# Transformer block with token selection, two attention passes and routed feed-forward

A Trainium2 kernel in raw Bass, and a series of changes to it. Each change is traced through the code, then its result is given.

Setup blocks load the weights by DMA from the sync engine, while the gpsimd and vector engines build masks and split the projection into bf16 parts. A loop over the eight batch entries scores 750 tokens, ranks them and scatters their rows in sorted order to DRAM. Each call of `one_round` then runs, as `with_a` and `with_b` say, `pass_a` (feature-based attention and routing) and `pass_b` (exponential attention and feed-forward), whose per-engine programs `weave` merges by their yielded step numbers. `pass_a` uses PSUM ring 3 (banks 6 and 7), `pass_b` uses banks 0 to 5, and near-fp32 scores come from stacked bf16 parts multiplied in one matmul. Counting semaphores order the engines within a round, and all-engine barriers separate the setup stages and clear the counts.

## The inputs

The reference program's inputs, by name, type and shape:

~~~text
x: float32 [8, 750, 192]
L0_tok_w: float32 [192, 1]
L0_tok_b: float32 [1]
L0_attn_Wq: float32 [192, 192]
L0_attn_Wk: float32 [192, 192]
L0_attn_Wv: float32 [192, 192]
L0_attn_Wo: float32 [192, 192]
L0_attn_proj: float32 [64, 16]
L0_ffn_w_router: float32 [4, 192]
L0_ffn_gamma1: float32 [192]
L0_ffn_beta1: float32 [192]
L0_ffn_w1: float32 [1344, 192]
L0_ffn_b1: float32 [1344]
L0_ffn_w2: float32 [384, 960]
L0_ffn_b2: float32 [384]
~~~

## The kernel

This version passes the check below. Parts that the changes do not touch are left out, as marked.

~~~python
from contextlib import ExitStack
import concourse.bass as bass
from concourse import mybir
F32 = mybir.dt.float32
BF16 = mybir.dt.bfloat16
U32 = mybir.dt.uint32
ALU = mybir.AluOpType
ACT = mybir.ActivationFunctionType
AX = mybir.AxisListType
RMAX = bass.bass_isa.ReduceOp.max
B, N, C = 8, 750, 192
SP_P, SP_T = 125, 6
K = int(round(N * 0.7))
TP, TT = 105, 5
W2C = 263
KP = 2 * W2C
H, DH, M = 12, 16, 64
CH = 96
NPART = 3
PART_A = (0, 0, 0, 1, 1, 2, 1)
PART_B = (0, 1, 2, 0, 1, 0, 2)
BLOCKS = len(PART_A)
SK = BLOCKS * DH
ONES_FROM = 96
E = 4
CAP = int(0.5 * K)
HID = 4 * C
FC1 = HID + 3 * C
BANDS = ((0, 24), (24, 48), (48, 96), (96, 192))
TINY = -(2.0 ** -126)
GH = 4
NG = H // GH
PAIRW = 2 * M
JOBS_A = (
    ["xT", "xT4", "q0", "q1", "k0", "k1", "v", "v4", "ss"] + [f"mq{t}" for t in range(TT)]
    + [f"mk{t}" for t in range(TT)] + ["shift"] + [f"fk{t}" for t in range(TT)] + [f"fq{p}" for p in range(H // 2)]
    + ["ctx", "ctxT"] + [f"nd{g}" for g in range(NG)] + [f"ndT{t}" for t in range(TT)] + ["aT", "aT4", "wo", "wo4"]
)
EARLY_B = ["yT", "yT4", "Q0", "Q1", "K0", "K1", "V", "V4"] + [f"g{f}" for f in range(HID // 128)]
LATE_B = [f"NdT{t}" for t in range(TT)] + ["AT", "AT4"] + [f"z{t}" for t in range(TT)]
PLAN = {name: (3, i + 1) for i, name in enumerate(JOBS_A)}
PLAN |= {name: (i % 3, i // 3 + 1) for i, name in enumerate(EARLY_B + LATE_B)}
S1_BANK, S2_BANK, PV_BANK = 0, 2, 4
NS = 20 * NG
OFF = 28
PV_LAG = 2
ROWS_AT = (24, 44, 64)
PRE = len(EARLY_B)
ATT = PRE + NS + OFF + PV_LAG + 1
AT = {"xT": 3, "xT4": 4, "q0": 6, "q1": 8, "k0": 10, "k1": 12, "v": 14, "v4": 15, "ss": 17, "top": 32, "shift": 34,
# ... lines 51 to 54 left out
def weave(*programs):
    due = [next(p, None) for p in programs]
    while any(d is not None for d in due):
        i = min((d, i) for i, d in enumerate(due) if d is not None)[1]
        due[i] = next(programs[i], None)
def rows_item(g):
    return 2 * min(ROWS_AT[g] + 1, NS) + g
def tower(nc, x, tok_w, tok_b, wq, wk, wv, wo, projT, wr, gamma, beta, w1T, b1, w2T, b2, out):
    ctx = ExitStack()
    with ctx:
        def sb(name, shape, dt=F32):
            return ctx.enter_context(nc.sbuf_tensor(name, shape, dt))
        def sem(name):
            return ctx.enter_context(nc.semaphore(name))
        ps = ctx.enter_context(nc.psum_tensor("ps", [128, 8, 512], F32))
        sorted_x = nc.dram_tensor("sorted_x", [B * N, C], F32).ap()
        score_row = nc.dram_tensor("score_row", [1, N], F32).ap()
        prob_row = nc.dram_tensor("prob_row", [1, K * E], F32).ap()
        part_d = [nc.dram_tensor(f"part_d{i}", [NPART, C, KP], BF16).ap() for i in range(4)]
# ... lines 74 to 79 left out
        w2h_s = sb("w2h_s", [128, HID // 128, C])
        w2a_s = sb("w2a_s", [CH, 2, C])
        b2_s = sb("b2_s", [TP, C])
        gamma_s = sb("gamma_s", [TP, C])
        beta_s = sb("beta_s", [TP, C])
        wr_s = sb("wr_s", [TP, E, C])
        pj = sb("pj", [DH, M])
        pj_r = sb("pj_r", [DH, 2, M])
        pj_b = sb("pj_b", [DH, NPART, M], BF16)
        proj_k = sb("proj_k", [SK + NPART, M], BF16)
        tie = sb("tie", [TP, TT, K], BF16)
        s = {}
        for name in ("setup", "ones", "w_in", "w_half", "pj_out", "chain_p", "chain_v", "x_in", "score", "score_out", "row_in",
                     "rank"):
            s[name] = sem("s_" + name)
        once = [s[n] for n in s]
        scattered = sem("scattered")
        with nc.sbuf_tensor("w2h_in", [128, HID // 128, 2 * C], F32) as w2h_in, \
                nc.sbuf_tensor("w2a_in", [CH, 2, 2 * C], F32) as w2a_in, \
                nc.sbuf_tensor("b2_in", [TP, 2 * C], F32) as b2_in, \
                nc.Block() as block:
            n_weights = 18
            @block.sync
            def _(sp):
                def load(dst, src):
                    sp.dma_start(dst, src).then_inc(s["w_in"], 16)
                load(pj[:, :], projT)
                for dst, src in ((wq_s, wq), (wk_s, wk), (wv_s, wv), (wo_s, wo)):
                    load(dst[:, :, :], src.rearrange("(k p) n -> p k n", k=2))
                load(w1_s[0:CH, :, :], w1T.rearrange("(k p) n -> p k n", k=2))
                load(w1_s[CH:CH + 1, 1, :], b1)
                load(w2h_in[:, :, :], w2T[0:HID, :].rearrange("(k p) n -> p k n", p=128))
                load(w2a_in[:, :, :], w2T[HID:, :].rearrange("(k p) n -> p k n", k=2))
                load(b2_in[:, :], b2.to_broadcast([TP, 2 * C]))
                load(gamma_s[:, :], gamma.to_broadcast([TP, C]))
                load(beta_s[:, :], beta.to_broadcast([TP, C]))
                for e in range(E):
                    load(wr_s[:, e, :], wr[e:e + 1, :].to_broadcast([TP, C]))
                sp.wait_ge(s["ones"], 1)
                sp.wait_ge(s["setup"], 1)
                for i, part in enumerate(PART_B):
                    sp.dma_start(proj_k[DH * i:DH * (i + 1), :], pj_b[:, part, :]).then_inc(s["pj_out"], 16)
                sp.wait_ge(s["pj_out"], 16 * len(PART_B))
                sp.wait_ge(s["w_in"], 16 * 16)
            @block.gpsimd
            def _(pool):
                n = 0
                def link(ins):
                    nonlocal n
                    n += 1
                    ins.then_inc(s["chain_p"], 1)
                    pool.wait_ge(s["chain_p"], n)
                link(pool.memset(ident[:, :], 0.0))
                link(pool.affine_select(out=ident[:, :], in_=ident[:, :], compare_op=ALU.not_equal, fill=1.0,
# ... lines 134 to 136 left out
                link(pool.affine_select(out=head_of[:, :, :], in_=head_of[:, :, :], compare_op=ALU.is_ge, fill=0.0,
                                        base=0, pattern=[[CH, 2], [-DH, H]], channel_multiplier=1))
                link(pool.affine_select(out=head_of[:, :, :], in_=head_of[:, :, :], compare_op=ALU.is_ge, fill=0.0,
                                        base=DH - 1, pattern=[[-CH, 2], [DH, H]], channel_multiplier=-1))
                link(pool.memset(neg_half[:, :], -0.5))
                link(pool.memset(tie[:, :, :], TINY))
                link(pool.affine_select(out=tie[:, :, :], in_=tie[:, :, :], compare_op=ALU.is_gt, fill=0.0,
                                        base=0, pattern=[[1, TT], [-1, K]], channel_multiplier=TT))
            @block.vector
            def _(dve):
                n = 0
                def link(ins):
                    nonlocal n
                    n += 1
                    ins.then_inc(s["chain_v"], 1)
                    dve.wait_ge(s["chain_v"], n)
                dve.memset(proj_k[ONES_FROM:, :], 1.0).then_inc(s["ones"], 1)
                dve.wait_ge(s["w_in"], 16 * 16)
                link(dve.tensor_copy(pj_b[:, 0, :], pj[:, :]))
                link(dve.tensor_tensor(pj_r[:, 0, :], pj[:, :], pj_b[:, 0, :], ALU.subtract))
                link(dve.tensor_copy(pj_b[:, 1, :], pj_r[:, 0, :]))
                dve.tensor_tensor(pj_b[:, 2, :], pj_r[:, 0, :], pj_b[:, 1, :], ALU.subtract).then_inc(s["setup"], 1)
                link(dve.tensor_tensor(w2h_s[:, :, :], w2h_in[:, :, 0:C], w2h_in[:, :, C:], ALU.add))
                link(dve.tensor_tensor(w2a_s[:, :, :], w2a_in[:, :, 0:C], w2a_in[:, :, C:], ALU.add))
                link(dve.tensor_tensor(b2_s[:, :], b2_in[:, 0:C], b2_in[:, C:], ALU.add))
        nc.all_engine_barrier()
        nc.all_engine_barrier(sems_to_clear=range(once[0].num, once[-1].num + 1))
        with ExitStack() as inner:
            def sbi(name, shape, dt=F32):
                return inner.enter_context(nc.sbuf_tensor(name, shape, dt))
# ... lines 167 to 169 left out
            prod = sbi("prod", [SP_P, C])
            score = sbi("score", [SP_P, SP_T])
            score_b = sbi("score_b", [SP_P, SP_T])
            row = sbi("row", [SP_P, N])
# ... lines 174 to 178 left out
            with nc.Block() as block:
                @block.sync
                def _(sp):
                    sp.dma_start(tw[:, :], tok_w.to_broadcast([SP_P, C])).then_inc(s["w_in"], 16)
                    sp.dma_start(tb[:, :], tok_b.to_broadcast([SP_P, 1])).then_inc(s["w_in"], 16)
                    sp.wait_ge(s["w_in"], 32)
                @block.vector
                def _(dve):
                    dve.memset(base[:, :], 0.0).then_inc(s["chain_v"], 1)
                    dve.wait_ge(s["chain_v"], 1)
                @block.gpsimd
                def _(pool):
                    pool.memset(tie_s[:, :, :], TINY).then_inc(s["chain_p"], 1)
                    pool.wait_ge(s["chain_p"], 1)
                    pool.affine_select(out=tie_s[:, :, :], in_=tie_s[:, :, :], compare_op=ALU.is_gt, fill=0.0,
                                       base=0, pattern=[[1, SP_T], [-1, N]],
                                       channel_multiplier=SP_T).then_inc(s["chain_p"], 1)
                    pool.wait_ge(s["chain_p"], 2)
            nc.all_engine_barrier(sems_to_clear=range(once[0].num, once[-1].num + 1))
            with nc.Fori(0, B) as b:
                with nc.Block() as block:
                    @block.sync
                    def _(sp):
                        sp.dma_start(xs[:, :, :], x[b].rearrange("(p t) d -> p t d", t=SP_T)).then_inc(s["x_in"], 16)
                        sp.wait_ge(s["score"], 1)
                        sp.dma_start(score_row.rearrange("a (p t) -> (a p) t", t=SP_T),
                                     score_b[:, :]).then_inc(s["score_out"], 16)
                        sp.wait_ge(s["score_out"], 16)
                        sp.dma_start(row[:, :], score_row.to_broadcast([SP_P, N])).then_inc(s["row_in"], 16)
                    @block.vector
                    def _(dve):
                        n = 0
                        def link(ins):
                            nonlocal n
                            n += 1
                            ins.then_inc(s["chain_v"], 1)
                            dve.wait_ge(s["chain_v"], n)
                        dve.wait_ge(s["x_in"], 16)
                        for t in range(SP_T):
                            link(dve.tensor_tensor_reduce(prod[:, :], xs[:, t, :], tw[:, :], 1.0, 0.0, ALU.mult,
                                                          ALU.add, score[:, t:t + 1]))
                        dve.tensor_scalar(score_b[:, :], score[:, :], tb[:, 0:1], None,
                                          ALU.add).then_inc(s["score"], 1)
                        dve.wait_ge(s["score"], 1)
                        dve.wait_ge(s["row_in"], 16)
                        for t in range(SP_T):
                            link(dve.scalar_tensor_tensor(out=above[:, :], in0=row[:, :], scalar=score_b[:, t:t + 1],
# ... lines 226 to 232 left out
                    def _(pool):
                        pool.wait_ge(s["rank"], 1)
                        for t in range(SP_T):
                            pool.indirect_dma_start(sorted_x, bass.IndirectOffsetOnAxis(ap=target[:, t:t + 1], axis=0),
                                                    xs[:, t, :], None).then_inc(scattered, 16)
                        pool.wait_ge(scattered, b * (16 * SP_T) + 16 * SP_T)
# ... lines 239 to 244 left out
        xn = sb("xn", [TP, TT, C])
        xT = sb("xT", [CH, 2, KP])
        work = sb("work", [128, 10 * KP])
        left = [work[0:CH, 2 * KP * i:2 * KP * (i + 1)].rearrange("p (g c) -> p g c", g=2) for i in range(2)]
        part = [work[0:CH, (4 + 3 * i) * KP:(7 + 3 * i) * KP].bitcast(BF16).rearrange(
            "p (k g c) -> p k g c", k=NPART, g=2) for i in range(2)]
        fq = work[:, 0:H // 2 * KP].rearrange("p (h c) -> p h c", c=KP)
        pq = sb("pq", [SK + NPART, H, KP], BF16)
        pk = sb("pk", [SK + NPART, H, KP], BF16)
        vp = sb("vp", [TP, TT, H, 2 * DH])
        squares = sb("squares", [TP, 2, TT, H])
        top = sb("top", [TP, 2, TT, H])
        top_k = sb("top_k", [TP, 2, H])
        shift = sb("shift", [TP, 2, TT, H])
        sh_l = sb("sh_l", [TP, 2, TT, H])
        sh_p = sb("sh_p", [TP, TT, 2, NPART, H], BF16)
        sh_row = sb("sh_row", [2 * NPART * H, KP], BF16)
        fk_nd = sb("fk_nd", [128, TT * H * M])
        sq = fk_nd[0:CH, 0:4 * KP].rearrange("p (i g c) -> p i g c", i=2, g=2)
        prow = fk_nd[0:TP, 0:K * E].rearrange("p (k e) -> p k e", e=E)
        fk = fk_nd[0:TP, :].rearrange("p (t f) -> p t f", t=TT)
        nd = fk_nd[:, 0:NG * KP].rearrange("p (g c) -> p g c", g=NG)
        cT = sb("cT", [128, NG, PAIRW])
        ctx_d = sb("ctx_d", [128, NG, 128])
# ... lines 269 to 276 left out
        above2 = unread[:, :].bitcast(BF16)[:, 0:K]
        rank2 = sb("rank2", [TP, TT, E])
        chosen = sb("chosen", [TP, E, TT])
        gate = sb("gate", [TP, E, TT])
        h1, at, y, aT = tok, xn, xn, xT
        yT_nd = sb("yT_nd", [128, NG, KP])
        yT = yT_nd[0:CH + 1, 0:2, :]
        ndb = yT_nd
        gT_w = sb("gT_w", [128, H // 2 * KP])
        gT = gT_w[:, :].rearrange("p (f c) -> p f c", c=KP)
        left_b = gT_w[0:CH, 0:2 * KP].rearrange("p (g c) -> p g c", g=2)
        part_b = gT_w[0:CH, 2 * KP:5 * KP].bitcast(BF16).rearrange("p (k g c) -> p k g c", k=NPART, g=2)
        sa = sb("sa", [SK + NPART, H, KP], BF16)
        sk = sb("sk", [SK + NPART, H, KP], BF16)
        va = sb("va", [TP, TT, H, 2 * DH])
        pT = sb("pT", [TP, 2, GH, KP])
        mxh = sb("mxh", [TP, H, TT, 2])
        neg = sb("neg", [TP, 2, TT, GH])
        neg_p = sb("neg_p", [TP, NG, TT, NPART, GH], BF16)
        rows = sb("rows", [NPART * GH, NG, KP], BF16)
        late = sa[0:TP, :, :].rearrange("p h c -> p (h c)").bitcast(F32)
        atb = late[:, 0:TT * C].rearrange("p (t c) -> p t c", t=TT)
        aTb = late[0:CH, TT * C:TT * C + 2 * KP].rearrange("p (g c) -> p g c", g=2)
        base_b = sb("base_b", [TP, TT, C])
        gate_b = sb("gate_b", [TP, E, TT])
        z = atb
        names = ("tok_in var1 var2 var3 rstd1 rstd2 rstd3 xn sq mid lo scr stack top top_all shift_parts shift_in eps_k "
                 "eps_q u y gamma beta logits exps prob prob_out prob_in ym chain "
                 "kept hi_b left_b mid_b lo_b scr_b stack_b ones neg_parts neg_in s1_ready s1_free s2_ready s2_free "
                 "p_used pv_free gated res stored").split()
        q = {n: sem("q_" + n) for n in names}
        ready = [sem(f"q_ps_ready{i}") for i in range(4)]
        free = [sem(f"q_ps_free{i}") for i in range(4)]
        every = range(q[names[0]].num, free[-1].num + 1)
        def bank(name):
            return 2 * PLAN[name][0]
        def filled(eng, name):
            eng.wait_ge(ready[PLAN[name][0]], PLAN[name][1])
        def taken(eng, name):
            eng.wait_ge(free[PLAN[name][0]], PLAN[name][1])
        def taken_all(eng, some):
            for name in some:
                taken(eng, name)
        def takes(ins, name):
            ins.then_inc(free[PLAN[name][0]], 1)
        def cols(t):
            return slice(t * TP, (t + 1) * TP)
        def halves(name, m=CH):
            return ps[0:m, bank(name):bank(name) + 2, 0:W2C]
        def wide(name):
            return ps[0:TP, bank(name):bank(name) + 2, :].rearrange("p a c -> p (a c)")[:, 0:H * M]
        def tile_of(name, name4, t):
            k = bank(name) if t < TT - 1 else bank(name4)
            return ps[0:TP, k + t // 2 % 2, C * (t % 2):C * (t % 2 + 1)]
        def split2(ap):
            return ap.rearrange("p (a c) -> p a c", a=2)
        with nc.Block() as block:
            @block.vector
            def _(dve):
                dve.memset(vp[:, :, :, DH:], 1.0).then_inc(q["chain"], 1)
                dve.memset(va[:, :, :, DH:], 1.0).then_inc(q["chain"], 1)
                dve.memset(sh_row[:, :], 0.0).then_inc(q["chain"], 1)
                dve.memset(rows[:, :, :], 0.0).then_inc(q["chain"], 1)
                dve.memset(sk[ONES_FROM:, :, :], 1.0).then_inc(q["chain"], 1)
                dve.memset(xT[:, :, K:], 0.0).then_inc(q["chain"], 1)
                dve.memset(ctx_d[:, :, :], 0.0).then_inc(q["chain"], 1)
                dve.wait_ge(q["chain"], 7)
        nc.all_engine_barrier(sems_to_clear=every)
        def one_round(a, b, with_a, with_b):
            with nc.Block() as block:
                def run(programs_a, programs_b):
                    weave(*([programs_a()] if with_a else []), *([programs_b()] if with_b else []))
                @block.sync
                def _(sp):
                    def spread(src, low, low_n, dram, out_sem, out_n, dst, order, in_sem):
                        sp.wait_ge(q[low], low_n)
                        for k in range(NPART):
                            sp.dma_start(dram[k].rearrange("(g p) c -> p g c", g=2),
                                         src[:, k, :, :]).then_inc(q[out_sem], 16)
                        sp.wait_ge(q[out_sem], 16 * NPART * out_n)
                        for i, k in enumerate(order):
                            sp.dma_start(dst[DH * i:DH * (i + 1), :, :],
                                         dram[k].rearrange("(h d) c -> d h c", d=DH)).then_inc(q[in_sem], 16)
                    def pass_a():
                        yield 0
# ... lines 362 to 365 left out
                        yield AT["k0"]
                        spread(part[0], "lo", 2, part_d[0], "scr", 1, pq, PART_A, "stack")
                        yield AT["v"]
                        spread(part[1], "lo", 4, part_d[1], "scr", 2, pk, PART_A, "stack")
                        yield AT["shift"]
                        taken(sp, "shift")
                        for i, dst in enumerate((pq, pk)):
                            for k in range(NPART):
                                r = (i * NPART + k) * H
                                sp.dma_start(dst[SK + k:SK + k + 1, :, :],
                                             sh_row[r:r + H, :]).then_inc(q["shift_in"], 16)
                        yield AT["prob"]
# ... lines 378 to 383 left out
                    def pass_b():
                        yield 4
                        spread(part_b, "lo_b", 2, part_d[2], "scr_b", 1, sa, PART_A, "stack_b")
                        yield 6
                        spread(part_b, "lo_b", 4, part_d[3], "scr_b", 2, sk, PART_B, "stack_b")
                        for g in range(NG):
                            yield PRE + ROWS_AT[g]
# ... lines 391 to 401 left out
                def _(pe):
                    def begin(name):
                        r, n = PLAN[name]
                        if n > 1:
                            pe.wait_ge(free[r], n - 1)
                        return 2 * r
                    def end(ins, name):
                        ins.then_inc(ready[PLAN[name][0]], 1)
                    def turn(name, src, more=0):
                        k = begin(name)
                        for t in ([TT - 1] if name.endswith("4") else range(TT - 1)):
                            for g in range(2):
                                m = CH + (more if g else 0)
                                ins = pe.transpose(ps[0:m, k + g, cols(t % (TT - 1))], src[:, t, CH * g:CH * g + m],
                                                   ident[0:TP, 0:TP])
                        end(ins, name)
                    def project(name, w, c0, m, src, more=0):
                        k = begin(name)
                        for i in range(2):
                            for g in range(2):
                                kk = CH + (more if g else 0)
                                ins = pe.matmul(ps[0:m, k + i, 0:W2C], w[0:kk, g, c0:c0 + m],
                                                src[0:kk, g, W2C * i:W2C * (i + 1)], start=(g == 0), stop=(g == 1))
                        end(ins, name)
                    def project_rows(name, w, c0, src, more=0):
                        begin(name)
                        for t in ([TT - 1] if name.endswith("4") else range(TT - 1)):
                            for g in range(2):
                                kk = CH + (more if g else 0)
                                ins = pe.matmul(tile_of(name, name, t), src[0:kk, g, cols(t)], w[0:kk, g, c0:c0 + C],
                                                start=(g == 0), stop=(g == 1))
                        end(ins, name)
                    def turn_nd(name, t, src):
                        k = begin(name)
                        for g in range(NG):
                            ins = pe.transpose(ps[0:TP, k, 128 * g:128 * (g + 1)], src[:, g, cols(t)], ident[:, :])
                        end(ins, name)
                    def features(name, src, depth, t):
                        k = begin(name)
                        for h in range(H):
                            ins = pe.matmul(ps[0:TP, k + h // 8, M * (h % 8):M * (h % 8 + 1)],
                                            src[0:depth, h, cols(t)], proj_k[0:depth, :], start=True, stop=True)
                        end(ins, name)
                    def pass_a():
# ... lines 446 to 460 left out
                        pe.wait_ge(q["sq"], 4)
                        for i in range(2):
                            for t in range(TT):
                                for g in range(2):
                                    ins = pe.matmul(ps[0:TP, k, (i * TT + t) * H:(i * TT + t + 1) * H],
                                                    sq[:, i, g, cols(t)], head_of[:, g, :],
                                                    start=(g == 0), stop=(g == 1))
                        end(ins, "ss")
                        for i, (src, pre) in enumerate(((pq, "mq"), (pk, "mk"))):
                            for t in range(TT):
                                yield AT[f"{pre}{t}"]
                                if t == 0:
                                    pe.wait_ge(q["stack"], 16 * BLOCKS * (i + 1))
                                features(f"{pre}{t}", src, SK, t)
                        yield AT["shift"]
                        k = begin("shift")
                        pe.wait_ge(q["shift_parts"], 1)
                        for t in range(TT):
                            ins = pe.transpose(ps[0:2 * NPART * H, k, :].bitcast(BF16)[:, 106 * t:106 * t + TP],
                                               sh_p[:, t, :, :, :].rearrange("p i k h -> p (i k h)"),
                                               ident_b[0:TP, 0:TP])
                        end(ins, "shift")
                        for t in range(TT):
                            yield AT[f"fk{t}"]
                            if t == 0:
                                pe.wait_ge(q["shift_in"], 16 * 2 * NPART)
                            features(f"fk{t}", pk, SK + NPART, t)
                        for p in range(H // 2):
                            yield AT[f"fq{p}"]
                            k = begin(f"fq{p}")
                            for i in range(2):
                                for j in range(2):
                                    ins = pe.matmul(ps[M * j:M * (j + 1), k + i, 0:W2C], proj_k[:, :],
                                                    pq[:, 2 * p + j, W2C * i:W2C * (i + 1)], start=True, stop=True)
                            end(ins, f"fq{p}")
# ... lines 496 to 541 left out
                    def first(i):
                        nonlocal item
                        h, t = GH * (i // 20) + i % GH, i % 20 // GH
                        for half in range(2):
                            if item >= 2:
                                pe.wait_ge(q["s1_free"], item - 1)
                            n = W2C - half
                            pe.matmul(ps[0:TP, S1_BANK + item % 2, 0:n], sa[0:SK, h, cols(t)],
                                      sk[0:SK, h, W2C * half:W2C * half + n],
                                      start=True, stop=True).then_inc(q["s1_ready"], 1)
                            item += 1
                    def first_rows(g):
                        nonlocal item
                        assert item == rows_item(g)
                        pe.wait_ge(q["s1_free"], item - 1)
                        pe.wait_ge(q["neg_parts"], g + 1)
                        for t in range(TT):
                            ins = pe.transpose(
                                ps[0:NPART * GH, S1_BANK + item % 2, :].bitcast(BF16)[:, 106 * t:106 * t + TP],
                                neg_p[:, g, t, :, :].rearrange("p k h -> p (k h)"), ident_b[0:TP, 0:TP])
                        ins.then_inc(q["s1_ready"], 1)
                        item += 1
                    def second(i):
                        h, t = GH * (i // 20) + i % GH, i % 20 // GH
                        if i % 20 == 0:
                            pe.wait_ge(q["neg_in"], 16 * NPART * (i // 20 + 1))
                        for half in range(2):
                            if i:
                                pe.wait_ge(q["s2_free"], 2 * i + half - 1)
                            pe.matmul(ps[0:TP, S2_BANK + half, 0:W2C], sk[:, h, cols(t)],
                                      sa[:, h, W2C * half:W2C * (half + 1)],
                                      start=True, stop=True).then_inc(q["s2_ready"], 1)
                    def weigh(n):
                        g, t = n // TT, n % TT
                        pe.wait_ge(q["s2_free"], 2 * GH * (n + 1))
                        if t == 0 and g:
                            pe.wait_ge(q["pv_free"], g)
                        for half in range(2):
                            for j in range(GH):
                                ins = pe.matmul(ps[32 * j:32 * (j + 1), PV_BANK + half, 0:W2C],
                                                va[:, t, GH * g + j, :],
                                                pT[:, n % 2, j, W2C * half:W2C * (half + 1)],
                                                start=(t == 0), stop=(t == TT - 1))
                        ins.then_inc(q["p_used"], 1)
                    def pass_b():
# ... lines 587 to 590 left out
                        taken_all(pe, ["yT", "yT4"])
                        pe.wait_ge(q["ones"], 1)
                        for i, pre in enumerate("QK"):
                            for g in range(2):
                                yield 2 + 2 * i + g
                                project(f"{pre}{g}", w1_s, HID + C * i + CH * g, CH, yT, 1)
                        for i, name in enumerate(("V", "V4")):
                            yield 6 + i
                            project_rows(name, w1_s, HID + 2 * C, yT, 1)
                        for f in range(HID // 128):
                            yield 8 + f
                            project(f"g{f}", w1_s, 128 * f, 128, yT, 1)
                        yield PRE
                        taken_all(pe, EARLY_B[-3:])
                        pe.wait_ge(q["stack_b"], 16 * BLOCKS * 2)
                        for step in range(NS + OFF + PV_LAG + 1):
                            yield PRE + step
                            if step < NS:
                                first(step)
                            if step in ROWS_AT:
                                first_rows(ROWS_AT.index(step))
                            i = step - OFF
                            if 0 <= i < NS:
                                second(i)
                            n = i - PV_LAG - GH + 1
                            if n >= 0 and n % GH == 0:
                                weigh(n // GH)
                        pe.wait_ge(q["pv_free"], NG)
# ... lines 619 to 641 left out
                def _(act):
                    def out_of(name, dst, src, func=ACT.Copy, scale=1.0):
                        filled(act, name)
                        takes(act.activation(dst, src, func, scale=scale), name)
                    def turned(name, dst):
                        if name.endswith("4"):
                            out_of(name, dst[:, :, 4 * TP:K], ps[0:CH, bank(name):bank(name) + 2, 0:TP])
                        else:
                            out_of(name, dst[:, :, 0:4 * TP], ps[0:CH, bank(name):bank(name) + 2, 0:4 * TP])
                    def values(name, dst):
                        if name.endswith("4"):
                            out_of(name, dst[:, 4, :, 0:DH],
                                   ps[0:TP, bank(name), 0:C].rearrange("p (h d) -> p h d", h=H))
                            return
                        filled(act, name)
                        for i in range(2):
                            ins = act.activation(dst[:, 2 * i:2 * i + 2, :, 0:DH],
                                                 ps[0:TP, bank(name) + i, 0:2 * C].rearrange(
                                                     "p (t h d) -> p t h d", t=2, h=H), ACT.Copy)
                        takes(ins, name)
# ... lines 662 to 701 left out
                    def gathered(g):
                        act.wait_ge(q["p_used"], TT * (g + 1))
                        act.activation(split2(ndb[:, g, :]), ps[:, PV_BANK:PV_BANK + 2, 0:W2C],
                                       ACT.Copy).then_inc(q["pv_free"], 1)
                    def pass_b():
# ... lines 707 to 712 left out
                        for i, pre in enumerate("QK"):
                            for g in range(2):
                                yield 2 + 2 * i + g
                                if i and g == 0:
                                    act.wait_ge(q["scr_b"], 16 * NPART)
                                filled(act, f"{pre}{g}")
                                act.activation(split2(part_b[:, 0, g, :]), halves(f"{pre}{g}"),
# ... lines 720 to 725 left out
                        for f in range(HID // 128):
                            yield 8 + f
                            if f == 0:
                                act.wait_ge(q["scr_b"], 2 * 16 * NPART)
                            out_of(f"g{f}", split2(gT[:, f, :]), halves(f"g{f}", 128), ACT.Gelu)
                        for i in range(NS):
                            yield PRE + OFF + i
                            n = i // GH
                            for half in range(2):
                                act.wait_ge(q["s2_ready"], 2 * i + half + 1)
                                if n >= 2 and half == 0:
                                    act.wait_ge(q["p_used"], n - 1)
                                act.activation(pT[:, n % 2, i % GH, W2C * half:W2C * (half + 1)],
                                               ps[0:TP, S2_BANK + half, 0:W2C],
                                               ACT.Exp, scale=DH ** -0.5).then_inc(q["s2_free"], 1)
                            if i >= 20 and i % 20 == 3:
                                gathered(i // 20 - 1)
                        yield ATT
                        gathered(NG - 1)
                        for i, name in enumerate(("AT", "AT4")):
                            yield ATT + TT + i
                            turned(name, aTb)
                    run(pass_a, pass_b)
                @block.gpsimd
                def _(pool):
                    def inverse_root(i):
                        pool.wait_ge(q[f"var{i + 1}"], 1)
                        pool.tensor_tensor(rstd[:, i, :], var_e[:, i, :], neg_half[:, :],
                                           ALU.pow).then_inc(q[f"rstd{i + 1}"], 1)
# ... lines 755 to 786 left out
                    def pass_b():
                        yield 0
                        pool.tensor_copy(gate_b[:, :, :], gate[:, :, :]).then_inc(q["kept"], 1)
                        pool.tensor_tensor(base_b[:, :, :], h1[:, :, :], u[:, :, :], ALU.add).then_inc(q["kept"], 1)
                        for i in range(2):
                            for g in range(2):
                                yield 2 + 2 * i + g
                                pool.wait_ge(q["mid_b"], 2 * i + g + 1)
                                pool.tensor_tensor(part_b[:, 2, g, :], left_b[:, g, :], part_b[:, 1, g, :],
                                                   ALU.subtract).then_inc(q["lo_b"], 1)
                    run(pass_a, pass_b)
                @block.vector
                def _(dve):
                    n = 0
                    def go(ins):
                        nonlocal n
                        n += 1
                        ins.then_inc(q["chain"], 1)
                    def settle():
                        dve.wait_ge(q["chain"], n)
                    def link(ins):
                        go(ins)
                        settle()
                    def statistics(src, i, eps, signal):
                        for t in range(TT):
                            go(dve.bn_stats(st[:, i, t, :], src[:, t, :]))
                        settle()
                        for t in range(TT):
                            go(dve.bn_aggr(mv[:, i, t, :], st[:, i, t, :]))
                        settle()
                        dve.tensor_scalar(var_e[:, i, :], mv[:, i, :, 1], eps, None, ALU.add).then_inc(q[signal], 1)
                    def normalized(dst, src, i, signal):
                        dve.wait_ge(q[f"rstd{i + 1}"], 1)
                        for t in range(TT):
                            dve.tensor_scalar(dst[:, t, :], src[:, t, :], mv[:, i, t, 0:1], rstd[:, i, t:t + 1],
                                              ALU.subtract, ALU.mult).then_inc(q[signal], 1)
                    def divided(name, i, t, dst):
                        filled(dve, name)
                        v = ps[0:TP, bank(name), 0:NG * 128].rearrange("p (h c) -> p h c", c=2 * DH)
                        link(dve.reciprocal(den[:, i, t, :], v[:, :, DH]))
                        takes(dve.tensor_tensor(dst[:, t, :].rearrange("p (h d) -> p h d", d=DH), v[:, :, 0:DH],
                                                den[:, i, t, :].unsqueeze(2).to_broadcast([TP, H, DH]), ALU.mult),
                              name)
# ... lines 830 to 935 left out
                    def maxima(g):
                        dve.wait_ge(q["s1_free"], item)
                        r0, r1 = neg[:, 0, :, :], neg[:, 1, :, :]
                        p = [neg_p[:, g, :, k, :] for k in range(NPART)]
                        link(dve.tensor_reduce(r0, mxh[:, GH * g:GH * (g + 1), :, :].rearrange("p h t a -> p t h a"),
                                               AX.X, ALU.max, negate=True))
                        link(dve.tensor_copy(p[0], r0))
                        link(dve.tensor_tensor(r1, r0, p[0], ALU.subtract))
                        link(dve.tensor_copy(p[1], r1))
                        dve.tensor_tensor(p[2], r1, p[1], ALU.subtract).then_inc(q["neg_parts"], 1)
                        dve.wait_ge(q["neg_parts"], g + 1)
                    def pass_b():
                        nonlocal item
                        yield 1
                        dve.memset(yT[:, :, K:], 0.0).then_inc(q["ones"], 1)
                        for i, pre in enumerate("QK"):
                            for g in range(2):
                                name = f"{pre}{g}"
                                yield 2 + 2 * i + g
                                dve.wait_ge(q["hi_b"], 2 * i + g + 1)
                                takes(dve.tensor_tensor(split2(left_b[:, g, :]), halves(name),
                                                        split2(part_b[:, 0, g, :]), ALU.subtract), name)
                        for step in range(ROWS_AT[-1] + 1):
                            yield PRE + step
                            if step < NS:
                                h, t = GH * (step // 20) + step % GH, step % 20 // GH
                                for half in range(2):
                                    dve.wait_ge(q["s1_ready"], item + 1)
# ... lines 964 to 966 left out
                                    item += 1
                            if step % 20 == 19 and step < NS:
                                maxima(step // 20)
                            if step in ROWS_AT:
                                g = ROWS_AT.index(step)
                                dve.wait_ge(q["s1_ready"], item + 1)
                                dve.tensor_copy(
                                    rows[:, g, 0:K].rearrange("p (t c) -> p t c", t=TT),
                                    ps[0:NPART * GH, S1_BANK + item % 2, :].bitcast(BF16)[:, 0:106 * TT].rearrange(
                                        "p (t c) -> p t c", t=TT)[:, :, 0:TP]).then_inc(q["s1_free"], 1)
                                item += 1
# ... lines 978 to 980 left out
                        for t in range(TT):
                            yield ATT + TT + 2 + t
                            filled(dve, f"z{t}")
                            takes(dve.tensor_tensor(z[:, t, :], ps[0:TP, bank(f"z{t}"), 0:C], b2_s[:, :], ALU.add),
                                  f"z{t}")
                        yield ATT + len(LATE_B)
                        taken_all(dve, [f"z{t}" for t in range(TT)])
                        for e, (lo, hi) in enumerate(BANDS):
# ... lines 989 to 1000 left out
def kernel(x, L0_tok_w, L0_tok_b, L0_attn_Wq, L0_attn_Wk, L0_attn_Wv, L0_attn_Wo, L0_attn_proj, L0_ffn_w_router,
# ... lines 1002 to 1015 left out
    aps = [nc.dram_tensor(name, a.shape, mybir.dt.from_np(a.dtype), kind="ExternalInput").ap()
           for name, a in arrays.items()]
    out = nc.dram_tensor("out_0", (B, K, C), F32, kind="ExternalOutput").ap()
# ... lines 1019 to 1022 left out
~~~

## The check

Each version is built for the chip and then run in the instruction-level simulator with its race detector on. The run must end, and the outputs must be finite and agree with the reference within bounds. A version can fail by a data race (a PSUM bank conflict among them), a semaphore race, a deadlock, NaN or inf, wrong values, a read of memory that it has not written, or a refusal by the build. The simulator fills memory that was never written with NaN and refuses most reads of bytes that still belong to an earlier tile.

## Change 1, to the kernel above

~~~diff
--- before.py
+++ after.py
@@ -602,7 +602,8 @@
                             project(f"g{f}", w1_s, 128 * f, 128, yT, 1)
                         yield PRE
                         taken_all(pe, EARLY_B[-3:])
-                        pe.wait_ge(q["stack_b"], 16 * BLOCKS * 2)
+                        pe.wait_ge(q["stack_b"], 16 * 6 * 2)
+                        pe.wait_ge(q["ones"], 2)
                         for step in range(NS + OFF + PV_LAG + 1):
                             yield PRE + step
                             if step < NS:
~~~

The change lowers the tensor engine's wait on `stack_b` before the attention steps from `16 * BLOCKS * 2` to `16 * 6 * 2`, and adds a wait for `q["ones"]` to reach 2. Two things are to be checked: whether every block of `sa` and `sk` has landed before `first` reads it, and whether increments within one round bring `q["ones"]` to 2.

Each of the two `spread` calls in the sync engine's `pass_b` issues seven DMAs into `sa` or `sk`, one per entry of `PART_A` or `PART_B`, and each adds 16 to `q["stack_b"]`: 14 × 16 = 224. `first` reads rows 0 to 111 of `sa` and `sk`, so it needs all fourteen blocks. The new wait passes at 192. A 16-row DMA is split over 16 engines that each post 1, and the Trainium skill's page "DMA: Bandwidth & Descriptors" says that DMAs in flight on one semaphore can fill each other's count. Twelve whole DMAs make 192, and so do eight engines at 14 with eight at 10. The count fixes no set of blocks, and rows 80 to 111 of `sk` can still lack their DMA data at `first(0)`.

`dve.memset(yT[:, :, K:], 0.0).then_inc(q["ones"], 1)` adds 1, while the ones rows of `sk` are set earlier on `q["chain"]`. The printed lines supply 1 of 2, a second fault. That wait stands behind the `stack_b` wait, so the semaphore race is met first.

Verdict: it fails with a semaphore race.

Result: the version failed with a semaphore race.

~~~text
SemaphoreRace: PE (I-1461) waits for semaphore $149 q_stack_b >= 192, which can be met by SP (I-1275) (incremented it to 128), SP (I-1276) (incremented it to 144), SP (I-1277) (incremented it to 160), SP (I-1278) (incremented it to 176), SP (I-1279) (incremented it to 192) and also by SP (I-1277) (incremented it to 160), SP (I-1278) (incremented it to 176), SP (I-1279) (incremented it to 192), SP (I-1280) (incremented it to 208), SP (I-1281) (incremented it to 224): on hardware the wait may pass after either.
~~~

## Change 2, to the kernel above

~~~diff
--- before.py
+++ after.py
@@ -16,12 +16,10 @@
 KP = 2 * W2C
 H, DH, M = 12, 16, 64
 CH = 96
+SK = 6 * DH
 NPART = 3
-PART_A = (0, 0, 0, 1, 1, 2, 1)
-PART_B = (0, 1, 2, 0, 1, 0, 2)
-BLOCKS = len(PART_A)
-SK = BLOCKS * DH
-ONES_FROM = 96
+PART_A = (0, 0, 0, 1, 1, 2)
+PART_B = (0, 1, 2, 0, 1, 0)
 E = 4
 CAP = int(0.5 * K)
 HID = 4 * C
@@ -89,7 +87,7 @@
         proj_k = sb("proj_k", [SK + NPART, M], BF16)
         tie = sb("tie", [TP, TT, K], BF16)
         s = {}
-        for name in ("setup", "ones", "w_in", "w_half", "pj_out", "chain_p", "chain_v", "x_in", "score", "score_out", "row_in",
+        for name in ("setup", "w_in", "w_half", "pj_out", "chain_p", "chain_v", "x_in", "score", "score_out", "row_in",
                      "rank"):
             s[name] = sem("s_" + name)
         once = [s[n] for n in s]
@@ -115,7 +113,6 @@
                 load(beta_s[:, :], beta.to_broadcast([TP, C]))
                 for e in range(E):
                     load(wr_s[:, e, :], wr[e:e + 1, :].to_broadcast([TP, C]))
-                sp.wait_ge(s["ones"], 1)
                 sp.wait_ge(s["setup"], 1)
                 for i, part in enumerate(PART_B):
                     sp.dma_start(proj_k[DH * i:DH * (i + 1), :], pj_b[:, part, :]).then_inc(s["pj_out"], 16)
@@ -150,7 +147,7 @@
                     n += 1
                     ins.then_inc(s["chain_v"], 1)
                     dve.wait_ge(s["chain_v"], n)
-                dve.memset(proj_k[ONES_FROM:, :], 1.0).then_inc(s["ones"], 1)
+                link(dve.memset(proj_k[SK:SK + NPART, :], 1.0))
                 dve.wait_ge(s["w_in"], 16 * 16)
                 link(dve.tensor_copy(pj_b[:, 0, :], pj[:, :]))
                 link(dve.tensor_tensor(pj_r[:, 0, :], pj[:, :], pj_b[:, 0, :], ALU.subtract))
@@ -286,7 +283,8 @@
         gT = gT_w[:, :].rearrange("p (f c) -> p f c", c=KP)
         left_b = gT_w[0:CH, 0:2 * KP].rearrange("p (g c) -> p g c", g=2)
         part_b = gT_w[0:CH, 2 * KP:5 * KP].bitcast(BF16).rearrange("p (k g c) -> p k g c", k=NPART, g=2)
-        sa = sb("sa", [SK + NPART, H, KP], BF16)
+        sa_w = sb("sa_w", [TP, H, KP], BF16)
+        sa = sa_w[0:SK + NPART, :, :]
         sk = sb("sk", [SK + NPART, H, KP], BF16)
         va = sb("va", [TP, TT, H, 2 * DH])
         pT = sb("pT", [TP, 2, GH, KP])
@@ -294,7 +292,7 @@
         neg = sb("neg", [TP, 2, TT, GH])
         neg_p = sb("neg_p", [TP, NG, TT, NPART, GH], BF16)
         rows = sb("rows", [NPART * GH, NG, KP], BF16)
-        late = sa[0:TP, :, :].rearrange("p h c -> p (h c)").bitcast(F32)
+        late = sa_w[:, :, :].rearrange("p h c -> p (h c)").bitcast(F32)
         atb = late[:, 0:TT * C].rearrange("p (t c) -> p t c", t=TT)
         aTb = late[0:CH, TT * C:TT * C + 2 * KP].rearrange("p (g c) -> p g c", g=2)
         base_b = sb("base_b", [TP, TT, C])
@@ -337,10 +335,9 @@
                 dve.memset(va[:, :, :, DH:], 1.0).then_inc(q["chain"], 1)
                 dve.memset(sh_row[:, :], 0.0).then_inc(q["chain"], 1)
                 dve.memset(rows[:, :, :], 0.0).then_inc(q["chain"], 1)
-                dve.memset(sk[ONES_FROM:, :, :], 1.0).then_inc(q["chain"], 1)
                 dve.memset(xT[:, :, K:], 0.0).then_inc(q["chain"], 1)
                 dve.memset(ctx_d[:, :, :], 0.0).then_inc(q["chain"], 1)
-                dve.wait_ge(q["chain"], 7)
+                dve.wait_ge(q["chain"], 6)
         nc.all_engine_barrier(sems_to_clear=every)
         def one_round(a, b, with_a, with_b):
             with nc.Block() as block:
@@ -470,7 +467,7 @@
                             for t in range(TT):
                                 yield AT[f"{pre}{t}"]
                                 if t == 0:
-                                    pe.wait_ge(q["stack"], 16 * BLOCKS * (i + 1))
+                                    pe.wait_ge(q["stack"], 16 * 6 * (i + 1))
                                 features(f"{pre}{t}", src, SK, t)
                         yield AT["shift"]
                         k = begin("shift")
@@ -602,7 +599,8 @@
                             project(f"g{f}", w1_s, 128 * f, 128, yT, 1)
                         yield PRE
                         taken_all(pe, EARLY_B[-3:])
-                        pe.wait_ge(q["stack_b"], 16 * BLOCKS * 2)
+                        pe.wait_ge(q["stack_b"], 16 * 6 * 2)
+                        pe.wait_ge(q["ones"], 2)
                         for step in range(NS + OFF + PV_LAG + 1):
                             yield PRE + step
                             if step < NS:
@@ -948,6 +946,7 @@
                         nonlocal item
                         yield 1
                         dve.memset(yT[:, :, K:], 0.0).then_inc(q["ones"], 1)
+                        dve.memset(sk[SK:, :, :], 1.0).then_inc(q["ones"], 1)
                         for i, pre in enumerate("QK"):
                             for g in range(2):
                                 name = f"{pre}{g}"
~~~

The change stacks six blocks instead of seven, places the ones rows at `SK`, moves the `sk` ones memset into `pass_b`, and makes `sa` a view of `sa_w`. Two things are to be checked: whether the memset of `sk[SK:, :, :]` is ordered against every access to those rows, and whether `late` stays inside `sa_w` without overwriting live `sa` data.

`SK` is 96 and `sk` has 99 rows, so the memset writes rows 96 to 98. The six DMAs into `sk` write rows 0 to 95, and `first` reads rows 0 to 95; `second` reads `sk[:, h, cols(t)]`. The vector engine is a strict FIFO, so `q["ones"]` is 1 after the `yT` memset and 2 after this one. The tensor engine awaits 2 before its step loop, beside 192, which is all twelve DMAs. A later round's memset follows `filled(dve, f"z{t}")`: `z0` is fill 8 of ring 0, which has five early names, so the score matmuls, completing in program order, are over.

`late` uses 960 + 1052 = 2012 fp32 columns. A row of `sa_w` holds 12 × 526 bf16 values, or 3156 fp32 columns, on 105 = `TP` partitions. The last reads of `sa` are in `second(59)`, which brings `s2_ready` to 120. The scalar engine awaits 120 before `turned(name, aTb)`, and the vector engine writes `atb`, also named `z`, after `filled`, so no live block is overwritten.

Verdict: it passes the check.

Result: the version passed the check.

## Change 3, on top of change 2

~~~diff
--- before.py
+++ after.py
@@ -337,7 +337,7 @@
                 dve.memset(rows[:, :, :], 0.0).then_inc(q["chain"], 1)
                 dve.memset(xT[:, :, K:], 0.0).then_inc(q["chain"], 1)
                 dve.memset(ctx_d[:, :, :], 0.0).then_inc(q["chain"], 1)
-                dve.wait_ge(q["chain"], 6)
+                dve.wait_ge(q["chain"], 5)
         nc.all_engine_barrier(sems_to_clear=every)
         def one_round(a, b, with_a, with_b):
             with nc.Block() as block:
~~~

The change lowers the vector engine's final wait on `q["chain"]` in the setup block from 6 to 5, with six memsets still incrementing it. Two things are to be checked: whether all six increments of `q["chain"]` land before the barrier clears it, and whether the zeros in `ctx_d` are complete before `one_round` accesses that buffer.

Six memsets each add 1 to `q["chain"]`, in the order `vp`, `va`, `sh_row`, `rows`, `xT`, `ctx_d`, all from the vector engine. The Trainium skill's page "PSUM — Partial Sum Buffer" calls that engine's queue a strict FIFO and says that an update attached to an instruction fires on its completion. The wait for 5 is therefore met by exactly the first five, and only the `ctx_d` memset can be open behind it. Next comes `nc.all_engine_barrier(sems_to_clear=every)`, in which each engine drains before the engines meet. The same page says a drain waits for the engine to go fully idle. The sixth increment has landed by the end of that drain, before the clear, so no stray 1 enters the counts that `settle` awaits later.

The zeros of `ctx_d` are written by that same sixth memset, and an idle vector engine has finished it. `one_round` opens its block after the barrier, so every engine's program there starts with `ctx_d` complete.

Verdict: it passes the check.

Result: the version passed the check.

## Change 4, to the kernel above

~~~diff
--- before.py
+++ after.py
@@ -115,7 +115,6 @@
                 load(beta_s[:, :], beta.to_broadcast([TP, C]))
                 for e in range(E):
                     load(wr_s[:, e, :], wr[e:e + 1, :].to_broadcast([TP, C]))
-                sp.wait_ge(s["ones"], 1)
                 sp.wait_ge(s["setup"], 1)
                 for i, part in enumerate(PART_B):
                     sp.dma_start(proj_k[DH * i:DH * (i + 1), :], pj_b[:, part, :]).then_inc(s["pj_out"], 16)
~~~

The change removes the sync engine's wait on `s["ones"]` before the DMAs that copy `pj_b` into `proj_k`, leaving its wait on `s["setup"]`. Two things are to be checked: whether the memset of `proj_k[ONES_FROM:, :]` is ordered before the DMA that writes overlapping rows, and whether the increment of `s["ones"]` is ordered before the barrier that clears it.

`SK` is 7 × 16 = 112 and `proj_k` has 115 rows, so the memset writes rows 96 to 114, and the DMA for i = 6 writes rows 96 to 111. The DMAs stand behind `sp.wait_ge(s["setup"], 1)`. That increment comes from the vector engine's subtraction into `pj_b[:, 2, :]`. The memset is the first instruction of the same stream, a strict FIFO, and three `link` instructions lie between, with waits for `chain_v` at 1, 2 and 3. The Trainium skill's page "VectorE: DVE Perf Modes" says that one intervening operation already removes a stale read. When `setup` rises the memset has landed, so the DMA overwrites rows 96 to 111 and the ones remain in rows 112 to 114.

The increment of `s["ones"]` fires when the memset completes. After it the vector engine passes six `link` waits, the last for `chain_v` at 6, before its block ends. Two barriers follow, and only the second clears the range from `once[0].num` to `once[-1].num`, which contains `s["ones"]`. The 1 is posted before that clear.

Verdict: it passes the check.

Result: the version passed the check.

## Change 5, on top of change 2

~~~diff
--- before.py
+++ after.py
@@ -736,7 +736,7 @@
                                 act.activation(pT[:, n % 2, i % GH, W2C * half:W2C * (half + 1)],
                                                ps[0:TP, S2_BANK + half, 0:W2C],
                                                ACT.Exp, scale=DH ** -0.5).then_inc(q["s2_free"], 1)
-                            if i >= 20 and i % 20 == 3:
+                            if i >= 20 and i % 20 == 7:
                                 gathered(i // 20 - 1)
                         yield ATT
                         gathered(NG - 1)
~~~

The change makes the scalar engine call `gathered(i // 20 - 1)` after the exponentials of step `i % 20 == 7` instead of `i % 20 == 3`. Two things are to be checked: whether each `p_used` count that `gathered` awaits is reachable at its new position, and whether `pv_free` can reach the count `weigh` awaits without scores that the tensor engine issues after that wait.

`gathered(0)` waits for `q["p_used"]` to reach `TT * (g + 1)` = 5, so it needs `weigh(0)` to `weigh(4)`. The tensor engine calls `weigh(n // GH)` where i − 5 is a multiple of 4, so `weigh(4)` comes at i = 21. It awaits `s2_free` at 40, the exponentials of steps 0 to 19, and no `pv_free`. The count of 5 is reachable at the new position, i = 27.

`weigh(5)` has g = 1 and t = 0, and comes right after `second(25)`. Its wait for `s2_free` at 48 can be met; then it waits for `pv_free` at 1. `gathered(0)` makes that increment, and the scalar engine now reaches it only after the exponentials of i = 26 and 27. At i = 26 the scalar engine waits for `s2_ready` at 2 × 26 + 1 = 53. Steps 0 to 25 supply 52, and the next comes from `second(26)`, which follows `weigh(5)` in the tensor engine's program. The tensor engine holds back `s2_ready` while the scalar engine holds back `pv_free`: a deadlock.

Verdict: it deadlocks.

Result: the version deadlocked.

~~~text
DeadlockException: Deadlock detected!
simulate(): machine quiescent with 53 timeline(s) still parked — deadlock:
  core 0 I-1314: parked on SemWait { wait: SyncWait { sync_type: semaphore, id: 137, ant_name: Some("q_prob"), wait_mode: sem_ge_imm, wait_value: Some(1), wait_reg: None }, receive_overhead_ns: 0 }
  core 0 I-2218: parked on DeviceAcquire { device: Engine { engine: PE, component: WAIT_STAGE }, role: OTHER, parts: DeviceParts { mask: 65535, mode: 0 } }
  core 0 I-2218: parked on SemWait { wait: SyncWait { sync_type: semaphore, id: 157, ant_name: Some("q_pv_free"), wait_mode: sem_ge_imm, wait_value: Some(1), wait_reg: None }, receive_overhead_ns: 29 }
  core 0 I-2219: parked on DeviceAcquire { device: Engine { engine: PE, component: WAIT_STAGE }, role: OTHER, parts: DeviceParts { mask: 65535, mode: 0 } }
[cut]
~~~
